# A change to a kernel

A Trainium2 kernel in raw Bass. Each change is traced through the code before it is run; then its result is given, and at the end why.

## The inputs

The reference program's inputs, by name, type and shape:

~~~text
L0_attn_a_x: float32 [4, 1024, 512]
L0_attn_a_Wqkv: float32 [512, 1536]
L0_attn_a_bqkv: float32 [1536]
L0_attn_a_Wo: float32 [512, 512]
L0_attn_a_bo: float32 [512]
L0_attn_b_W_in: float32 [5152, 512]
L0_attn_b_conv_w: float32 [4608, 1, 4]
L0_attn_b_conv_b: float32 [4608]
L0_attn_b_z_bias: float32 [512]
L0_attn_b_D: float32 [32]
L0_attn_b_W_out: float32 [512, 512]
L0_ffn_Wr: float32 [512, 8]
L0_ffn_br: float32 [8]
L0_ffn_Wd: float32 [8, 512, 16]
L0_ffn_bd: float32 [8, 16]
L0_ffn_Wu: float32 [8, 16, 512]
L0_ffn_bu: float32 [8, 512]
~~~

## The kernel

This version passes the check below. Parts that the changes do not touch are left out, as marked.

~~~python
from contextlib import ExitStack
import concourse.bass as bass
from concourse import mybir
F32 = mybir.dt.float32
F32R = mybir.dt.float32r
BF16 = mybir.dt.bfloat16
ALU = mybir.AluOpType
ACT = mybir.ActivationFunctionType
AX = mybir.AxisListType
P = 128
NB = 4
L = 1024
D = 512
TT = L // P
HALF = TT // 2
KT = D // P
HB = 512
# ... lines 18 to 33 left out
NEG = -1.0e30
# ... lines 35 to 39 left out
NH, NS, HD = 32, 64, 16
PAIRS = NH // 2
# ... lines 42 to 44 left out
TAPS = 4
XZ_BANK = [0, 2, 4, 2, 0, 2, 4, 2]
# ... lines 47 to 52 stand in the diff
    def wait(self, eng, n, k):
        eng.wait_ge(self.sem, n * self.per + (k + 1))
class Chain:
    def __init__(self, eng, sem, per, n):
        self.eng, self.sem, self.per, self.n, self.k = eng, sem, per, n, 0
    def done(self, ins):
        self.k += 1
        ins.then_inc(self.sem, 1)
    def wait(self):
        self.eng.wait_ge(self.sem, self.n * self.per + self.k)
    def link(self, ins):
        self.done(ins)
        self.wait()
    def end(self):
        assert self.k == self.per, (self.sem, self.k, self.per)
def bc(ap, axis, n):
    a = ap.unsqueeze(axis)
    s = list(a.shape)
    s[axis] = n
    return a.broadcast_to(s)
def hybrid_layer(nc, x, Wqkv, bqkv, Wo, bo, W_in, conv_w, conv_b, z_bias, Dskip, W_out,
                 Wr, br, Wd, bd, Wu, bu, out):
    with ExitStack() as ctx:
        def sb(name, shape, dt=F32, at=ctx):
            return at.enter_context(nc.sbuf_tensor(name, shape, dt))
        def sem(name):
            return ctx.enter_context(nc.semaphore(name))
        def signal(name, per):
# ... lines 81 to 86 stand in the diff
        with ExitStack() as c2:
            wo = sb("wo", [P, KT, D], at=c2)
# ... lines 89 to 94 left out
        ident = sb("ident", [P, P])
# ... lines 96 to 98 left out
        tri = sb("tri", [P, P])
        after = sb("after", [P, P], F32R)
        onesr = sb("onesr", [P, P], F32R)
        ones = sb("ones", [P, P])
        before = sb("before", [P, E, E])
        halfs = sb("halfs", [P, TT])
        headof = sb("headof", [P, 2])
# ... lines 106 to 117 left out
        stats = sb("stats", [P, TT, 6])
        mv = sb("mv", [P, TT, 2])
# ... lines 120 to 125 stand in the diff
        s_load = sem("s_load")
        s_pre_act = sem("s_pre_act")
# ... lines 128 to 131 left out
        s_pre_st = sem("s_pre_st")
# ... lines 133 to 137 left out
        s_tick = sem("s_tick")
# ... lines 139 to 145 left out
        wv_lo = signal("wv_lo", 1)
# ... lines 147 to 151 left out
        ln_rstd = signal("ln_rstd", 2)
# ... lines 153 to 162 left out
        qkw_lo = signal("qkw_lo", 1)
# ... lines 164 to 166 left out
        vg_done = signal("vg_done", 1)
# ... lines 168 to 178 left out
        o_scaled = signal("o_scaled", 2)
# ... lines 180 to 189 left out
        al_dve = signal("al_dve", TT)
        sp_act = signal("sp_act", 3)
        a_dve = signal("a_dve", 1)
# ... lines 193 to 195 left out
        xzw_lo = signal("xzw_lo", 2 * KT)
        s_xz = [sem(f"s_xz{i}") for i in range(2)]
        xz_pe = signal("xz_pe", 8)
        xz_act = signal("xz_act", 8)
        xz_dve = signal("xz_dve", 8)
        xt_pe = signal("xt_pe", KT)
        xt_act = signal("xt_act", KT)
# ... lines 203 to 205 left out
        cp_pool = signal("cp_pool", 1)
# ... lines 207 to 222 stand in the diff
        dt_act = signal("dt_act", 1)
# ... lines 224 to 230 stand in the diff
        y_mid = signal("y_mid", 1)
        y_dve = signal("y_dve", 1)
        s_ysave = sem("s_ysave")
# ... lines 234 to 239 stand in the diff
        s_ze = sem("s_ze")
        s_zero = sem("s_zero")
# ... lines 242 to 253 stand in the diff
                eng.sem_inc(s.sem, 1)
        def barrier(eng, b):
            eng.sem_inc(s_tick, 1)
            eng.drain().then_inc(s_bar, 1)
            eng.wait_ge(s_bar, b * 5 + 10)
            eng.sem_inc(s_tick, 1)
        def first_barrier(eng):
            eng.drain().then_inc(s_bar, 1)
            eng.wait_ge(s_bar, 5)
            eng.sem_inc(s_tick, 1)
        with ExitStack() as c:
            tiles = sb("tiles", [P, 2, KT, KT * P], at=c)
            arow = sb("arow", [NH, D], at=c)
            afterf = sb("afterf", [P, P], at=c)
# ... lines 268 to 273 stand in the diff
            VG = sb("VG", [P, TT, P], at=c)
            OT = sb("OT", [P, GROUPS, L], at=c)
# ... lines 276 to 305 left out
        with ExitStack() as c:
            with ExitStack() as c2:
                xT = sb("xT", [P, KT, L], at=c2)
                zs = sb("zs", [P, KT, L], at=c2)
# ... lines 310 to 339 stand in the diff
        etmp2 = LM[:, 2:4, :].rearrange("p a c -> p (a c)")
# ... lines 341 to 351 left out
        def _(sp):
# ... lines 353 to 394 left out
            sp.wait_ge(s_pre_bul, 1)
# ... lines 396 to 402 stand in the diff
            with sp.Fori(0, NB) as b:
                for t in range(TT):
                    sp.wait_ge(s_out[t], b * 16 + 16)
                    sp.dma_start(X[:, t, :], x[bass.ds(b, 1), t * P:(t + 1) * P, :].rearrange("a p d -> p (a d)")).then_inc(s_x[t], 16)
                sp.wait_ge(s_bar, b * 5 + 5)
                sp.sem_inc(s_tick, 1)
# ... lines 409 to 432 left out
                    sp.dma_start(win_raw[:, t % 2, 0, 1].rearrange("p k n -> p (k n)"), in_dram[r]).then_inc(s_xz[t % 2], 16)
# ... lines 434 to 439 stand in the diff
                    xz_weights(t)
                for par in range(2):
                    pair_weights(par, par, 1)
                for t in range(2, 2 * KT + 2):
                    xz_pe.wait(sp, b, t - 1)
                    if t < 2 * KT:
# ... lines 446 to 451 stand in the diff
                        sp.sem_inc(s_tick, 1)
                    y_dve.wait(sp, b * PAIRS + j, 1)
                    for c4 in range(4):
                        sp.dma_start(yt[q * 32:(q + 1) * 32, :].rearrange("p (a c l) -> p a c l", a=2, c=4)[:, :, c4, :],
                                     y1[c4 * 32:(c4 + 1) * 32, :, :]).then_inc(s_ysave, 16)
                for last in (False, True):
                    with (sp.Fori(0, KT - 1) if not last else ExitStack()) as i:
                        m_ = KT - 1 if last else i
                        for q in range(4):
                            j = m_ * 4 + q
                            if not (last and q >= 2):
                                bc_pe.wait(sp, b * PAIRS + j, 2)
                                sp.sem_inc(s_tick, 1)
                                for w in range(2):
                                    pair_weights(j + 2, q % 2, w)
# ... lines 467 to 473 stand in the diff
                sp.sem_inc(s_tick, 1)
# ... lines 475 to 484 left out
        def _(pe):
# ... lines 486 to 569 left out
            with pe.Fori(0, NB) as b:
# ... lines 571 to 670 left out
                row_product(lambda dst, k, t0, first, end:
# ... lines 672 to 677 stand in the diff
                    for k in range(KT):
                        i = three(ps[:, 2 + t % 2, 0:WIN], uh[:, k, tok], ul[:, k, tok],
# ... lines 680 to 682 left out
                def decays():
                    a_dve.wait(pe, b, 1)
                    for at, lhs in ((0, after), (WIN, onesr)):
                        for part, src in enumerate((ah, al)):
# ... lines 687 to 698 stand in the diff
                    i.then_inc(xt_pe.sem, 1)
                for t in range(2 * KT):
                    xzw_lo.wait(pe, b, t + 1)
                    if t == 1:
                        al_dve.wait(pe, b, TT)
                    if t >= 3 and t != 2:
                        xz_dve.wait(pe, b, t - 1 if t % 2 else t - 3)
                    for c in range(2):
                        for k in range(KT):
                            i = three(ps[:, XZ_BANK[t] + c, :], win[:, t % 2, 0, 0, k, :], win[:, t % 2, 0, 1, k, :],
                                      uh[:, k, c * HB:(c + 1) * HB], ul[:, k, c * HB:(c + 1) * HB], k == 0, k == KT - 1)
# ... lines 710 to 715 stand in the diff
                    if w == 0 and c == 0:
                        bcw_lo.wait(pe, n, 1)
                    if c == 0 and not first:
                        bc_dve.wait(pe, n - 1, w + 1)
                    for k in range(KT):
                        i = three(ps[:, 2 * w + c, :], win[:, par, w, 0, k, :], win[:, par, w, 1, k, :],
                                  uh[:, k, c * HB:(c + 1) * HB], ul[:, k, c * HB:(c + 1) * HB],
# ... lines 723 to 801 stand in the diff
                        turn_x(KT - 1)
# ... lines 803 to 814 stand in the diff
                            b * 2 + 1, lambda: gate.wait(pe, b, KT - 1), lambda: gate.wait(pe, b, KT))
# ... lines 816 to 818 left out
        def _(act):
# ... lines 820 to 863 left out
            def pair_hi(n, par, occ):
                act.wait_ge(s_bc[par], occ * 32 + 32)
                act.copy(win[:, par, :, 0], win_raw[:, par, :, 1]).then_inc(bcw_hi.sem, 1)
            with act.Fori(0, NB) as b:
# ... lines 868 to 921 left out
                def wide(bank):
                    return ps[:, bank:bank + 2, :].rearrange("p a c -> p (a c)")
                def tokens_of_x(m):
                    xt_pe.wait(act, b, m + 1)
                    act.copy(Xtok[:, :, m * P:(m + 1) * P],
                             wide(6).rearrange("p (c n) -> p c n", c=NC)).then_inc(xt_act.sem, 1)
                for t in range(2 * KT):
# ... lines 929 to 933 left out
                    else:
                        if t >= 2:
                            xz_dve.wait(act, b, t - 1)
                        act.activation(etmp, wide(XZ_BANK[t]), ACT.Exp, scale=-1.0, bias=nzb[:, m:m + 1]).then_inc(s_ze, 1)
                        act.wait_ge(s_ze, b * KT + (m + 1))
                        act.activation(etmp, etmp, ACT.Identity, bias=1.0).then_inc(xz_act.sem, 1)
                    if t == 1:
# ... lines 941 to 946 stand in the diff
                        xz_hi(t + 2)
                    elif t % 2 == 0:
                        pair_hi(b * PAIRS, 0, b * 8)
                def tap(n, par, w):
                    if w == 0:
                        cp_pool.wait(act, n, 1)
                    bc_pe.wait(act, n, w + 1)
                    act.activation((Bt, Ct)[w][:, par, :], wide(2 * w), ACT.Identity, scale=cpt[:, par, w, TAPS - 1:TAPS],
                                   bias=cpt[:, par, w, TAPS:TAPS + 1]).then_inc(bc_act.sem, 1)
# ... lines 956 to 990 stand in the diff
                        tokens_of_x(KT - 1)
                for last in (False, True):
                    with (act.Fori(0, PAIRS // 2 - 1) if not last else ExitStack()) as i_:
                        j2 = PAIRS // 2 - 1 if last else i_
# ... lines 995 to 1002 left out
        def _(dve):
# ... lines 1004 to 1108 left out
            def wide(bank):
                return ps[:, bank:bank + 2, :].rearrange("p a c -> p (a c)")
            def pair_lo(n, par):
                bcw_hi.wait(dve, n, 1)
                dve.tensor_tensor(win[:, par, :, 1], win_raw[:, par, :, 1], win[:, par, :, 0].bitcast(F32),
                                  ALU.subtract).then_inc(bcw_lo.sem, 1)
            with dve.Fori(0, NB) as b:
# ... lines 1116 to 1184 left out
                dve.tensor_scalar(a_raw[:, :, :], a_raw[:, :, :], 0.0, -1.0, ALU.max, ALU.mult).then_inc(s_ma, 1)
                dve.wait_ge(s_ma, b * 3 + 1)
                dve.tensor_tensor(a_f[:, :, :], a_raw[:, :, :], a_abs[:, :, :], ALU.subtract).then_inc(s_ma, 1)
                dve.wait_ge(s_ma, b * 3 + 2)
# ... lines 1189 to 1194 stand in the diff
                                                     dst[:, k:L], ALU.mult, ALU.add)
# ... lines 1196 to 1238 stand in the diff
                    if ahead:
                        conv_pair(n + 1, 1 - par, 1)
                bcw_lo.wait(dve, b * PAIRS, 1)
# ... lines 1242 to 1244 left out
                def gate_tile(m, n):
                    dve.wait_ge(s_ysave, n * 64 + 128)
                    one = slice(m, m + 1) if isinstance(m, int) else bass.ds(m, 1)
# ... lines 1248 to 1258 left out
                    dve.tensor_tensor(tile(gl), zm, tile(gh).bitcast(F32), ALU.subtract).then_inc(gate.sem, 1)
                for last in (False, True):
                    with (dve.Fori(0, KT - 1) if not last else ExitStack()) as i_:
# ... lines 1262 to 1268 stand in the diff
                        gate_tile(m, b * PAIRS + m * 4 + 3)
# ... lines 1270 to 1273 left out
        def _(pool):
# ... lines 1275 to 1277 left out
            for dst, value in fills:
                a = dst[tuple(slice(None) for _ in dst.shape)]
# ... lines 1280 to 1285 stand in the diff
            def select(dst, pattern, cm, base, op, fill):
                return pool.affine_select(out=dst, in_=dst, compare_op=op, fill=fill, base=base,
                                          pattern=pattern, channel_multiplier=cm)
            select(ident[:, :], [[-1, P]], 1, 0, ALU.not_equal, 1.0).then_inc(s_const, 1)
# ... lines 1290 to 1293 left out
            select(afterf[:, :], [[-1, P]], 1, 0, ALU.is_gt, 0.0).then_inc(s_mask, 1)
            pool.wait_ge(s_mask, len(fills) + 1)
            pool.tensor_copy(after[:, :], afterf[:, :])
# ... lines 1297 to 1302 stand in the diff
                    pool.wait_ge(s_pre_ca, n * 2 + 5)
# ... lines 1304 to 1307 left out
            def until(sig, n, k):
                sig.wait(pool, n, k)
                pool.sem_inc(s_tick, 1)
            def inverse_roots(n):
                for h in range(2):
                    until(ln_var, n, h + 1)
                    hs = slice(h * HALF, (h + 1) * HALF)
# ... lines 1315 to 1320 left out
            with pool.Fori(0, NB) as b:
# ... lines 1322 to 1374 left out
                pool.sem_inc(s_tick, 1)
                def taps_of(n, j, par):
                    pool.tensor_copy(cpt[:, par, 0, :], conv[:, bass.ds(j + KT, 1), :].rearrange("p a k -> p (a k)"))
                    pool.tensor_copy(cpt[:, par, 1, :], conv[:, bass.ds(j + KT + PAIRS, 1), :].rearrange("p a k -> p (a k)")
# ... lines 1379 to 1410 stand in the diff
                        i = pool.tensor_scalar(SB_[:, 1:NC, h, :], Sc[:, h * HD:(h + 1) * HD, 0:NC - 1].rearrange("p q c -> p c q"),
                                               headof[:, h:h + 1], None, ALU.mult)
                    i.then_inc(st_pool.sem, 1)
                    keep(2)
                    keep(3)
                taps_of(b * PAIRS, 0, 0)
                until(xt_act, b, KT)
                for last in (False, True):
                    with (pool.Fori(0, PAIRS // 2 - 1) if not last else ExitStack()) as i_:
                        j2 = PAIRS // 2 - 1 if last else i_
# ... lines 1421 to 1448 left out
~~~

## The check

Each version is built for the chip and then run in the instruction-level simulator with its race detector on. The run must end, and the outputs must be finite and agree with the reference within bounds. A version can fail by a data race, a semaphore race, a deadlock, NaN or inf, wrong values, a read of memory that it has not written, or a refusal by the build. The simulator fills memory that was never written with NaN and refuses most reads of bytes that still belong to an earlier tile.

## Change 1, to the kernel above

~~~diff
--- before.py
+++ after.py
@@ -47,6 +47,9 @@
 NC = L // P
 EPS = 1e-5
 WIN = 256
+GRID = 3072.0
+CROWS = 4 + 4 * 2 * NC
+SEG_BANK = [6, 7, 7, 4]
 class Signal:
     def __init__(self, sem, per):
         self.sem, self.per = sem, per
@@ -81,6 +84,9 @@
             return Signal(sem(name), per)
         in_dram = nc.dram_tensor("in_t", (CONV_TILES + KT, P, KT * P), F32, kind="Internal").ap()
         wout_dram = nc.dram_tensor("wout_t", (P, KT * D), F32, kind="Internal").ap()
+        grid_dram = nc.dram_tensor("grid_t", (CROWS, 2 * L), F32, kind="Internal").ap()
+        cum_dram = nc.dram_tensor("cum_t", (PAIRS, 4, 2 * NC, P), F32, kind="Internal").ap()
+        ed_dram = nc.dram_tensor("ed_t", (NH, NC, P), F32, kind="Internal").ap()
         X = sb("X", [P, TT, D])
         uh = sb("uh", [P, KT, L], F32R)
         ul = sb("ul", [P, KT, L], F32R)
@@ -120,6 +126,7 @@
         veps = sb("veps", [P, TT])
         rstd = sb("rstd", [P, TT])
         xh = sb("xh", [P, 2, D])
+        sl = [sb(f"sl{i}", [CROWS, P], F32R) for i in range(2)]
         ps = ctx.enter_context(nc.psum_tensor("ps", [P, 8, HB], F32))
         s_const = sem("s_const")
         s_mask = sem("s_mask")
@@ -207,16 +214,22 @@
         bc_pe = signal("bc_pe", 2)
         bc_act = signal("bc_act", 2)
         bc_dve = signal("bc_dve", 2)
-        ar_pool = signal("ar_pool", 1)
-        cd_act = signal("cd_act", 1)
+        xd_pool = signal("xd_pool", 1)
+        cm_dve = signal("cm_dve", 1)
+        cm_pe = signal("cm_pe", 1)
+        cm_act = signal("cm_act", 1)
+        cm_low = signal("cm_low", 1)
+        ed_in = signal("ed_in", 1)
+        ed_act = signal("ed_act", 1)
+        s_cumw = sem("s_cumw")
+        s_grid = sem("s_grid")
+        s_cum = [sem(f"s_cum{i}") for i in range(2)]
+        s_ed = [sem(f"s_ed{i}") for i in range(2)]
         xp_pool = signal("xp_pool", 1)
-        seg_pool = signal("seg_pool", 4)
         sel_pool = signal("sel_pool", 4)
         st_pool = signal("st_pool", 1)
         bt_pe = signal("bt_pe", 2)
         bt_act = signal("bt_act", 2)
-        ed_pe = signal("ed_pe", 1)
-        ed_act = signal("ed_act", 1)
         ds_pe = signal("ds_pe", 1)
         ds_act = signal("ds_act", 1)
         dt_pe = signal("dt_pe", 1)
@@ -224,7 +237,7 @@
         scan = signal("scan", 1)
         seg_pe = signal("seg_pe", 4)
         seg_act = signal("seg_act", 4)
-        g_pe = signal("g_pe", 4)
+        g_pe = signal("g_pe", 2)
         m_dve = signal("m_dve", 4)
         yb_pe = signal("yb_pe", 1)
         ya_pe = signal("ya_pe", 1)
@@ -234,6 +247,8 @@
         s_ma = sem("s_ma")
         s_xzc = sem("s_xzc")
         s_bcc = [sem(f"s_bcc{w}") for w in range(2)]
+        s_grid_pool = sem("s_grid_pool")
+        s_grain = sem("s_grain")
         s_gate = sem("s_gate")
         s_kone = sem("s_kone")
         s_bias = sem("s_bias")
@@ -242,12 +257,12 @@
         gate = signal("gate", KT)
         SIGNALS_OF = {
             "vector": [wout_lo, bcw_lo, ln_var, ln_xh, ln_lo, v_done, w_add, pj_lo, a_max, o_copied, o_rec, z_dve, g_in, g_w, u_add,
-                       al_dve, a_dve, xz_dve, bc_dve, scan, m_dve, y_mid, y_dve, gate],
+                       al_dve, a_dve, cm_dve, cm_low, ed_in, xz_dve, bc_dve, scan, m_dve, y_mid, y_dve, gate],
             "scalar": [wout_hi, wv_hi, qkw_hi, xzw_hi, bcw_hi, ln_hi, pj_hi, m_act, ex, g_exp, t_act, sp_act, dc_act, xz_act, xt_act, bc_act,
-                       bt_act, ed_act, ds_act, dt_act, seg_act, cd_act],
-            "gpsimd": [wv_lo, qkw_lo, xzw_lo, ln_rstd, vg_done, o_scaled, cp_pool, ar_pool, xp_pool, seg_pool, sel_pool, st_pool],
+                       bt_act, cm_act, ed_act, ds_act, dt_act, seg_act],
+            "gpsimd": [wv_lo, qkw_lo, xzw_lo, ln_rstd, vg_done, o_scaled, cp_pool, xd_pool, xp_pool, sel_pool, st_pool],
             "tensor": [ln_tp, v_pe, w_pe, pj, a_pe, m_pe, st_pe, pv, z_pe, t_pe, u_pe, al_pe, dc_pe,
-                       xz_pe, xt_pe, bc_pe, bt_pe, ed_pe, ds_pe, dt_pe, seg_pe, g_pe, yb_pe, ya_pe],
+                       xz_pe, xt_pe, bc_pe, bt_pe, cm_pe, ds_pe, dt_pe, seg_pe, g_pe, yb_pe, ya_pe],
         }
         def start(eng, name):
             for s in SIGNALS_OF[name]:
@@ -268,6 +283,7 @@
             wdf = sb("wdf", [P, KT, ZC], at=c)
             buf = sb("buf", [3 * E, D], at=c)
             bul = sb("bul", [3 * E, D], F32R, at=c)
+            grid = sb("grid", [CROWS, 2 * L], at=c)
             rows = X[:, :, :].rearrange("p (a k) d -> p a k d", a=2)
         with ExitStack() as c:
             V = sb("V", [P, TT, D], at=c)
@@ -310,30 +326,37 @@
             gh = sb("gh", [P, KT, L], F32R, at=c)
             gl = sb("gl", [P, KT, L], F32R, at=c)
             Xtok = sb("Xtok", [P, NC, D], at=c)
-            Bt = sb("Bt", [P, 2, L], at=c)
-            Ct = sb("Ct", [P, 2, L], at=c)
-            CD = sb("CD", [P, NC, 2, P], at=c)
             with ExitStack() as c2:
                 a_raw = sb("a_raw", [P, NC, NH], at=c2)
                 a_abs = sb("a_abs", [P, NC, NH], at=c2)
+                a_f = sb("a_f", [P, NC, NH], at=c2)
+                ah = sb("ah", [P, NC, NH], F32R, at=c2)
+                al = sb("al", [P, NC, NH], F32R, at=c2)
+                a_up = sb("a_up", [P, NC, NH], at=c2)
+                a_1 = sb("a_1", [P, NC, 2, PAIRS], at=c2)
+                a_2 = sb("a_2", [P, NC, 2, PAIRS], at=c2)
+            with ExitStack() as c2:
+                sb("a_room", [P, L], at=c2)
+                sb("a_room2", [P, L], at=c2)
+                cums = sb("cums", [P, 4, 2 * P], F32R, at=c2)
+                cum2 = sb("cum2", [P, 2 * P], at=c2)
+                edx = sb("edx", [P, 2 * P], at=c2)
+                eds = sb("eds", [P, 2 * P], at=c2)
+            Bt = sb("Bt", [P, 2, L], at=c)
+            Ct = sb("Ct", [P, 2, L], at=c)
             BT = sb("BT", [P, NC, P], at=c)
             LM = sb("LM", [P, 4, HB], at=c)
-            segh = sb("segh", [P, 2, HB], F32R, at=c)
-            segl = sb("segl", [P, 2, HB], F32R, at=c)
+            sg = [sb(f"sg{i}", [CROWS, 2 * L], F32R, at=c) for i in range(2)]
             cpt = sb("cpt", [P, 2, 2, TAPS + 1], at=c)
             XP = sb("XP", [P, NC, 2, 2, HD], at=c)
             xd = sb("xd", [P, NC, 2, HD], at=c)
-            arep = sb("arep", [P, NC, 2, HD], at=c)
             E0 = sb("E0", [P, 2, HD, NC], at=c)
-            edec = sb("edec", [P, 2, P], at=c)
+            edec = sb("edec", [P, 2, 2, P], at=c)
             dS = sb("dS", [P, 2, P], at=c)
             dT = sb("dT", [P, 2 * HD, NC], at=c)
             Sc = dS[:, :, :].rearrange("p a t -> p (a t)").rearrange("p (q c) -> p q c", c=NC)
             SB_ = sb("SB", [P, NC, 2, HD], at=c)
             y1 = sb("y1", [P, 2, P], at=c)
-            a_f = sb("a_f", [P, NC, NH], at=c)
-            ah = sb("ah", [P, NC, NH], F32R, at=c)
-            al = sb("al", [P, NC, NH], F32R, at=c)
             dec = sb("dec", [P, NC, NH], at=c)
             etot = sb("etot", [P, NC, NH], at=c)
         etmp = LM[:, 0:2, :].rearrange("p a c -> p (a c)")
@@ -396,7 +419,9 @@
             sp.dma_start(bu3[2 * E:3 * E, :].bitcast(F32), bul[2 * E:3 * E, :].bitcast(F32)).then_inc(s_pre_st, 16)
             sp.wait_ge(s_pre_act, KT)
             sp.dma_start(wout_dram, wo[:, :, :].rearrange("p k n -> p (k n)")).then_inc(s_pre_st, 16)
-            sp.wait_ge(s_pre_st, 16 * 2)
+            sp.wait_ge(s_grid_pool, 5)
+            sp.dma_start(grid_dram, grid[:, :]).then_inc(s_pre_st, 16)
+            sp.wait_ge(s_pre_st, 16 * 3)
             first_barrier(sp)
             for t in range(TT):
                 sp.sem_inc(s_out[t], 16)
@@ -434,6 +459,35 @@
                 def pair_weights(j, par, w):
                     sp.dma_start(win_raw[:, par, w, 1].rearrange("p k n -> p (k n)"),
                                  in_dram[bass.ds(j + (KT + w * PAIRS), 1)].rearrange("a p f -> p (a f)")).then_inc(s_bc[par], 16)
+                def store_decays():
+                    cm_low.wait(sp, b, 1)
+                    for c4 in range(4):
+                        for h in range(2):
+                            rows_ = slice(c4 * NH + h * PAIRS, c4 * NH + (h + 1) * PAIRS)
+                            sp.dma_start(cum_dram.rearrange("j r (h e f) t -> j r h f e t", h=2, f=4)[:, :, h, c4],
+                                         cums[rows_, :, :].bitcast(F32).rearrange("p r (e t) -> p r e t", e=2)).then_inc(s_cumw, 16)
+                    ed_act.wait(sp, b, 1)
+                    for c4 in range(4):
+                        for h in range(2):
+                            rows_ = slice(c4 * NH + h * PAIRS, c4 * NH + (h + 1) * PAIRS)
+                            sp.dma_start(ed_dram.rearrange("(j h) (e f) t -> j h f e t", h=2, f=4)[:, h, c4],
+                                         eds[rows_, :].rearrange("p (e t) -> p e t", e=2)).then_inc(s_cumw, 16)
+                def pair_cums(j, par):
+                    one = bass.ds(j, 1)
+                    for g in range(2):
+                        at = g * (2 + 4 * NC)
+                        sp.dma_start(sg[par][at:at + 2, :].bitcast(F32),
+                                     cum_dram[one, 2 * g:2 * g + 2, :, :].rearrange("j r k t -> (j r) (k t)")).then_inc(s_cum[par], 16)
+                        sp.dma_start(sl[par][at + 2:at + 2 + 4 * NC, :].bitcast(F32),
+                                     cum_dram[one, 2 * g:2 * g + 2, :, :].rearrange("j r k t -> (j r k) t")).then_inc(s_cum[par], 16)
+                def pair_decay(j, par):
+                    two = bass.ds(j * 2, 2)
+                    for c4 in range(4):
+                        for h in range(2):
+                            at = c4 * 32 + h * HD
+                            src = ed_dram[bass.ds(j * 2 + h, 1), :, :].rearrange("h (e f) t -> h f e t", f=4)[:, c4]
+                            sp.dma_start(edec[at:at + HD, par, :, :],
+                                         src.rearrange("h e t -> (h e) t").partition_broadcast(HD)).then_inc(s_ed[par], 16)
                 for par in range(2):
                     sp.wait_ge(s_pre_out[par], 5 * 16)
                 for t in range(2):
@@ -446,6 +500,17 @@
                         xz_weights(t)
                     else:
                         pair_weights(t - 2 * KT, t % 2, 0)
+                    if t == 2:
+                        for par in range(2):
+                            sp.dma_start(sg[par][:, :].bitcast(F32), grid_dram).then_inc(s_grid, 16)
+                    if t == 4:
+                        store_decays()
+                    if t == 6:
+                        sp.wait_ge(s_cumw, b * 256 + 256)
+                        sp.wait_ge(s_grid, b * 32 + 32)
+                        pair_cums(0, 0)
+                        for par in range(2):
+                            pair_decay(par, par)
                 def save_y(j, q):
                     if q == 0:
                         gate.wait(sp, b, m_)
@@ -467,7 +532,11 @@
                             elif q == 2:
                                 bc_pe.wait(sp, b * PAIRS + j, 2)
                                 sp.dma_start(wout_raw, wout_dram.rearrange("p (k n) -> p k n", k=KT)).then_inc(s_wout, 16)
+                            if not (last and q == 3):
+                                pair_cums(j + 1, (q + 1) % 2)
                             save_y(j, q)
+                            if not (last and q >= 2):
+                                pair_decay(j + 2, q % 2)
                 sp.wait_ge(s_ysave, b * (PAIRS * 64) + (PAIRS * 64 + 64))
                 w_pe.wait(sp, b * 2 + 1, TT)
                 first_weights()
@@ -672,6 +741,8 @@
                             pe.matmul(dst, OT[:, k, t0:t0 + P], wo[:, k, :], start=first, stop=end),
                             b * 2, lambda: o_scaled.wait(pe, b * 8 + 5, 2), lambda: o_scaled.wait(pe, b * 8 + 7, 2))
                 experts(b * 4 + 1, b * 2)
+                def quarter(c):
+                    return slice((c % 4) * 32, (c % 4 + 1) * 32), slice((c // 4) * P, (c // 4 + 1) * P)
                 def decay_logits(t, tok):
                     if t >= 2:
                         al_dve.wait(pe, b, t - 1)
@@ -687,12 +758,21 @@
                             i = pe.matmul(ps[:, 6, at:at + NC * NH], lhs[:, :], src[:, :, :].rearrange("p c h -> p (c h)"),
                                           start=(part == 0), stop=(part == 1))
                     i.then_inc(dc_pe.sem, 1)
+                def sums():
+                    cm_dve.wait(pe, b, 1)
+                    for k, src in enumerate((a_1, a_2)):
+                        for c in range(NC):
+                            rows_, cols = quarter(c)
+                            i = pe.matmul(ps[rows_, 7, cols.start + k * 2 * P:cols.stop + k * 2 * P], src[:, c, :, :].rearrange("p h j -> p (h j)"), tri[:, :],
+                                          start=True, stop=True)
+                    i.then_inc(cm_pe.sem, 1)
                 def turn_x(t):
                     xz_dve.wait(pe, b, 2 * t + 2)
                     if t >= 1:
                         xt_act.wait(pe, b, t)
                     else:
                         dc_act.wait(pe, b, 1)
+                        ed_in.wait(pe, b, 1)
                     for c in range(NC):
                         i = pe.transpose(ps[:, 6 + c // 4, (c % 4) * P:(c % 4 + 1) * P],
                                          xT[:, t, c * P:(c + 1) * P], ident[:, :])
@@ -710,6 +790,7 @@
                     i.then_inc(xz_pe.sem, 1)
                     if t == 1:
                         decays()
+                        sums()
                     elif t >= 2 and t % 2 == 0:
                         turn_x(t // 2 - 1)
                 def project_half(n, occ, par, w, c, first=False):
@@ -723,79 +804,74 @@
                                   k == 0, k == KT - 1)
                     if c:
                         i.then_inc(bc_pe.sem, 1)
-                def quarter(c):
-                    return slice((c % 4) * 32, (c % 4 + 1) * 32), slice((c // 4) * P, (c // 4 + 1) * P)
-                def mix(n, par, ahead):
+                def mix(n, par, ahead, occ):
                     def project_ahead(w, c):
                         if ahead is not None:
                             project_half(n + 1, ahead, 1 - par, w, c)
                     def segment(q):
-                        seg_pool.wait(pe, n, q + 1)
-                        if q == 1:
-                            ed_act.wait(pe, n, 1)
-                        if q >= 2:
-                            seg_act.wait(pe, n, q - 1)
-                        for part, src in enumerate((segh, segl)):
-                            i = pe.matmul(ps[:, 4 + 3 * (q % 2), :], after[:, :],
-                                          src[:, q % 2, :], start=(part == 0), stop=(part == 1))
-                        i.then_inc(seg_pe.sem, 1)
-                    def inner(q):
                         if q == 0:
-                            cd_act.wait(pe, n, 1)
-                        if q == 1:
+                            pe.wait_ge(s_cum[par], occ * 64 + 64)
+                        elif q == 1:
+                            bt_act.wait(pe, n, 2)
+                        elif q == 2:
+                            seg_act.wait(pe, n, 2)
+                        else:
                             dt_act.wait(pe, n, 1)
-                        if q >= 2:
-                            m_dve.wait(pe, n, q - 1)
-                        for c in (2 * q, 2 * q + 1):
-                            i = pe.matmul(ps[:, 5 + q % 2, (c % 2) * WIN:(c % 2 + 1) * WIN], Bt[:, par, c * P:(c + 1) * P],
-                                          CD[:, c, :, :].rearrange("p h t -> p (h t)"), start=True, stop=True)
+                        at = (q % 2) * L + (q // 2) * HB
+                        pe.matmul(ps[:, SEG_BANK[q], :], sl[par][:, :], sg[par][:, at:at + HB],
+                                  start=True, stop=True).then_inc(seg_pe.sem, 1)
+                    def inner(half):
+                        if half == 0:
+                            bc_dve.wait(pe, n, 2)
+                            seg_act.wait(pe, n, 1)
+                        else:
+                            m_dve.wait(pe, n, 2)
+                        for k in range(4):
+                            tok = slice((half * 4 + k) * P, (half * 4 + k + 1) * P)
+                            for h in range(2):
+                                hs = slice(h * NS, (h + 1) * NS)
+                                i = pe.matmul(ps[:, 5 + h, k * P:(k + 1) * P], Bt[hs, par, tok], Ct[hs, par, tok],
+                                              start=True, stop=True)
                         i.then_inc(g_pe.sem, 1)
                     project_ahead(0, 0)
                     bc_dve.wait(pe, n, 1)
                     y_dve.wait(pe, n, 0)
                     for c in range(NC):
-                        i = pe.transpose(ps[:, 4 + c // 4, (c % 4) * P:(c % 4 + 1) * P], Bt[:, par, c * P:(c + 1) * P], ident[:, :])
+                        i = pe.transpose(ps[:, 4 + 3 * (c // 4), (c % 4) * P:(c % 4 + 1) * P], Bt[:, par, c * P:(c + 1) * P], ident[:, :])
                         if c % 4 == 3:
                             i.then_inc(bt_pe.sem, 1)
-                    ar_pool.wait(pe, n, 1)
+                    segment(0)
+                    project_ahead(0, 1)
+                    bt_act.wait(pe, n, 2)
+                    xd_pool.wait(pe, n, 1)
                     for c in range(NC):
                         rows_, cols = quarter(c)
-                        i = pe.matmul(ps[rows_, 7, cols], arep[:, c, :, :].rearrange("p h q -> p (h q)"), tri[:, :], start=True, stop=True)
-                    i.then_inc(ed_pe.sem, 1)
-                    project_ahead(0, 1)
-                    bt_act.wait(pe, n, 2)
-                    for c in range(NC):
-                        rows_, cols = quarter(c)
-                        i = pe.matmul(ps[rows_, 6, cols], xd[:, c, :, :].rearrange("p h q -> p (h q)"), BT[:, c, :], start=True, stop=True)
+                        i = pe.matmul(ps[rows_, 4, cols], xd[:, c, :, :].rearrange("p h q -> p (h q)"), BT[:, c, :], start=True, stop=True)
                     i.then_inc(ds_pe.sem, 1)
-                    segment(0)
                     inner(0)
                     segment(1)
-                    project_ahead(1, 0)
                     ds_act.wait(pe, n, 1)
                     for a in range(2):
-                        i = pe.transpose(ps[:, 6, a * P:(a + 1) * P], dS[:, a, :], ident[:, :])
+                        i = pe.transpose(ps[:, 4, (2 + a) * P:(3 + a) * P], dS[:, a, :], ident[:, :])
                     i.then_inc(dt_pe.sem, 1)
+                    project_ahead(1, 0)
                     segment(2)
+                    segment(3)
                     inner(1)
-                    segment(3)
-                    inner(2)
-                    inner(3)
                     project_ahead(1, 1)
-                    seg_act.wait(pe, n, 3)
+                    seg_act.wait(pe, n, 4)
                     st_pool.wait(pe, n, 1)
                     for c in range(NC):
                         rows_, cols = quarter(c)
                         i = pe.matmul(ps[rows_, 4, cols], SB_[:, c, :, :].rearrange("p h q -> p (h q)"), Ct[:, par, c * P:(c + 1) * P], start=True, stop=True)
                     i.then_inc(yb_pe.sem, 1)
-                    seg_act.wait(pe, n, 4)
                     m_dve.wait(pe, n, 4)
                     xp_pool.wait(pe, n, 1)
                     for c in range(NC):
                         rows_, cols = quarter(c)
                         for h in range(2):
                             i = pe.matmul(ps[rows_, 7, cols], XP[:, c, h, :, :].rearrange("p g q -> p (g q)"),
-                                          LM[:, c // 2, ((c % 2) * 2 + h) * P:((c % 2) * 2 + h + 1) * P], start=(h == 0), stop=(h == 1))
+                                          LM[:, (c // 4) * 2 + h, (c % 4) * P:(c % 4 + 1) * P], start=(h == 0), stop=(h == 1))
                     i.then_inc(ya_pe.sem, 1)
                 for w in range(2):
                     if w:
@@ -803,12 +879,14 @@
                         xz_dve.wait(pe, b, 2 * KT)
                     for c in range(2):
                         project_half(b * PAIRS, b * 8, 0, w, c, first=True)
+                xt_act.wait(pe, b, KT)
+                pe.sem_inc(s_tick, 1)
                 for last in (False, True):
                     with (pe.Fori(0, PAIRS // 2 - 1) if not last else ExitStack()) as i_:
                         j2 = PAIRS // 2 - 1 if last else i_
                         for par in range(2):
                             n = b * PAIRS + j2 * 2 + par
-                            mix(n, par, None if last and par else b * 8 + j2 + par)
+                            mix(n, par, None if last and par else b * 8 + j2 + par, b * 8 + j2)
                 wout_lo.wait(pe, b, 1)
                 row_product(lambda dst, k, t0, first, end:
                             three(dst, gh[:, k, t0:t0 + P], gl[:, k, t0:t0 + P], woh[:, k, :], wol[:, k, :], first, end),
@@ -941,6 +1019,14 @@
                         dc_pe.wait(act, b, 1)
                         act.activation(dec[:, :, :].rearrange("p c h -> p (c h)"), ps[:, 6, 0:NC * NH], ACT.Exp)
                         act.activation(etot[:, :, :].rearrange("p c h -> p (c h)"), ps[:, 6, WIN:WIN + NC * NH], ACT.Exp).then_inc(dc_act.sem, 1)
+                        cm_pe.wait(act, b, 1)
+                        act.copy(cums[:, 0, :], ps[:, 7, 0:2 * P])
+                        act.copy(cums[:, 2, :], ps[:, 7, 2 * P:4 * P])
+                        act.copy(cum2[:, :], ps[:, 7, 2 * P:4 * P]).then_inc(cm_act.sem, 1)
+                    elif t == 2:
+                        ed_in.wait(act, b, 1)
+                        act.activation(eds[:, :], edx[:, :], ACT.Exp).then_inc(ed_act.sem, 1)
+                        tokens_of_x(m - 1)
                     elif t >= 2 and t % 2 == 0:
                         tokens_of_x(m - 1)
                     if t + 2 < 2 * KT:
@@ -956,35 +1042,29 @@
                 def mix(n, par, ahead, later):
                     for a in range(2):
                         bt_pe.wait(act, n, a + 1)
-                        act.copy(BT[:, a * 4:(a + 1) * 4, :], ps[:, 4 + a, :].rearrange("p (c n) -> p c n", c=4)).then_inc(bt_act.sem, 1)
-                    ed_pe.wait(act, n, 1)
-                    act.activation(edec[:, :, :].rearrange("p a t -> p (a t)"), ps[:, 7, 0:2 * P], ACT.Exp).then_inc(ed_act.sem, 1)
-                    bc_dve.wait(act, n, 2)
-                    for h in range(2):
-                        i = act.activation(CD[:, :, h, :], Ct[:, par, :].rearrange("p (c t) -> p c t", t=P),
-                                           ACT.Copy, scale=headof[:, h:h + 1])
-                    i.then_inc(cd_act.sem, 1)
+                        act.copy(BT[:, a * 4:(a + 1) * 4, :], ps[:, 4 + 3 * a, :].rearrange("p (c n) -> p c n", c=4)).then_inc(bt_act.sem, 1)
+                    def segment(q):
+                        seg_pe.wait(act, n, q + 1)
+                        act.activation(LM[:, q, :], ps[:, SEG_BANK[q], :], ACT.Exp).then_inc(seg_act.sem, 1)
+                    segment(0)
+                    if later is not None:
+                        pair_hi(n + 2, par, later)
                     if ahead:
                         tap(n + 1, 1 - par, 0)
                     ds_pe.wait(act, n, 1)
-                    act.copy(dS[:, :, :].rearrange("p a t -> p (a t)"), ps[:, 6, 0:2 * P]).then_inc(ds_act.sem, 1)
-                    def segment(q):
-                        seg_pe.wait(act, n, q + 1)
-                        act.activation(LM[:, q, :], ps[:, 4 + 3 * (q % 2), :], ACT.Exp).then_inc(seg_act.sem, 1)
-                    segment(0)
+                    act.copy(dS[:, :, :].rearrange("p a t -> p (a t)"), ps[:, 4, 0:2 * P]).then_inc(ds_act.sem, 1)
                     segment(1)
                     dt_pe.wait(act, n, 1)
                     for a in range(2):
                         i = act.copy(dT[:, :, a * 4:(a + 1) * 4].rearrange("p q f -> p f q"),
-                                     ps[:, 6, a * P:(a + 1) * P].rearrange("p (f q) -> p f q", f=4))
+                                     ps[:, 4, (2 + a) * P:(3 + a) * P].rearrange("p (f q) -> p f q", f=4))
                     i.then_inc(dt_act.sem, 1)
-                    if later is not None:
-                        pair_hi(n + 2, par, later)
                     segment(2)
                     segment(3)
                     if ahead:
                         tap(n + 1, 1 - par, 1)
                 pair_hi(b * PAIRS + 1, 1, b * 8)
+                act.wait_ge(s_cumw, b * 256 + 256)
                 for w in range(2):
                     tap(b * PAIRS, 0, w)
                     if w == 0:
@@ -1189,6 +1269,13 @@
                 dve.tensor_copy(ah[:, :, :], a_f[:, :, :]).then_inc(s_ma, 1)
                 dve.wait_ge(s_ma, b * 3 + 3)
                 dve.tensor_tensor(al[:, :, :], a_f[:, :, :], ah[:, :, :].bitcast(F32), ALU.subtract).then_inc(a_dve.sem, 1)
+                def by_pair(a):
+                    return a[:, :, :].rearrange("p c (j h) -> p c h j", h=2)
+                dve.tensor_scalar(a_up[:, :, :], a_f[:, :, :], GRID, None, ALU.add).then_inc(s_grain, 1)
+                dve.wait_ge(s_grain, b * 2 + 1)
+                dve.tensor_scalar(a_1[:, :, :, :], by_pair(a_up), -GRID, None, ALU.add).then_inc(s_grain, 1)
+                dve.wait_ge(s_grain, b * 2 + 2)
+                dve.tensor_tensor(a_2[:, :, :, :], by_pair(a_f), a_1[:, :, :, :], ALU.subtract).then_inc(cm_dve.sem, 1)
                 def taps(dst, src, par_of, ticks, sig):
                     for k in range(1, TAPS):
                         i = dve.scalar_tensor_tensor(dst[:, k:L], src[:, 0:L - k], par_of(TAPS - 1 - k),
@@ -1196,43 +1283,62 @@
                         if k < TAPS - 1:
                             ticks.link(i)
                     i.then_inc(sig.sem, 1)
+                def low_sums():
+                    cm_act.wait(dve, b, 1)
+                    dve.tensor_tensor(cums[:, 1, :], ps[:, 7, 0:2 * P], cums[:, 0, :].bitcast(F32), ALU.subtract)
+                    dve.tensor_tensor(cums[:, 3, :], cum2[:, :], cums[:, 2, :].bitcast(F32), ALU.subtract).then_inc(cm_low.sem, 1)
+                    dve.tensor_tensor(edx[:, :], ps[:, 7, 0:2 * P], cum2[:, :], ALU.add).then_inc(ed_in.sem, 1)
                 ch = Chain(dve, s_xzc, 12, b)
                 for t in range(2 * KT):
                     m = t // 2
                     xz_act.wait(dve, b, t + 1)
                     if t % 2:
                         taps(xT[:, m, :], wide(XZ_BANK[t]), lambda k: conv[:, m, k:k + 1], ch, xz_dve)
+                        if t == 1:
+                            low_sums()
                     else:
                         ch.link(dve.reciprocal(etmp2, etmp))
                         dve.scalar_tensor_tensor(zs[:, m, :], wide(XZ_BANK[t]), zb[:, m:m + 1], etmp2,
                                                  ALU.add, ALU.mult).then_inc(xz_dve.sem, 1)
                 ch.end()
+                def conv_tap(n, par, w, k):
+                    if k == 1:
+                        bc_act.wait(dve, n, w + 1)
+                    else:
+                        dve.wait_ge(s_bcc[w], n * 2 + (k - 1))
+                    dst, at = (Bt, Ct)[w], TAPS - 1 - k
+                    dve.scalar_tensor_tensor(dst[:, par, k:L], wide(2 * w)[:, 0:L - k], cpt[:, par, w, at:at + 1],
+                                             dst[:, par, k:L], ALU.mult, ALU.add).then_inc(
+                                                 bc_dve.sem if k == TAPS - 1 else s_bcc[w], 1)
                 def conv_pair(n, par, w):
-                    ch = Chain(dve, s_bcc[w], 2, n)
-                    bc_act.wait(dve, n, w + 1)
-                    taps((Bt, Ct)[w][:, par, :], wide(2 * w), lambda k: cpt[:, par, w, k:k + 1], ch, bc_dve)
-                    ch.end()
-                def mix(n, par, ahead, later):
+                    for k in range(1, TAPS):
+                        conv_tap(n, par, w, k)
+                def mix(n, par, occ, ahead, later):
                     def masked(q):
-                        g_pe.wait(dve, n, q + 1)
+                        g_pe.wait(dve, n, q // 2 + 1)
                         sel_pool.wait(dve, n, q + 1)
                         dve.tensor_tensor(LM[:, q, :], ps[:, 5 + q % 2, :], LM[:, q, :], ALU.mult).then_inc(m_dve.sem, 1)
+                    if later:
+                        pair_lo(n + 2, par)
+                    masked(0)
                     if ahead:
-                        conv_pair(n + 1, 1 - par, 0)
-                    masked(0)
+                        conv_tap(n + 1, 1 - par, 0, 1)
+                    masked(1)
                     dt_act.wait(dve, n, 1)
                     xp_pool.wait(dve, n, 1)
                     dve.tensor_tensor_scan(Sc[:, :, :].rearrange("p q c -> p (q c)"), E0[:, :, :, :].rearrange("p h q c -> p (h q c)"),
                                            dT[:, :, :].rearrange("p q c -> p (q c)"), 0.0, ALU.mult, ALU.add).then_inc(scan.sem, 1)
-                    masked(1)
+                    if ahead:
+                        conv_tap(n + 1, 1 - par, 0, 2)
                     masked(2)
-                    if later:
-                        pair_lo(n + 2, par)
                     masked(3)
+                    if ahead:
+                        conv_tap(n + 1, 1 - par, 0, 3)
                     yb_pe.wait(dve, n, 1)
+                    dve.wait_ge(s_ed[par], occ * 128 + 128)
                     dve.wait_ge(s_ysave, n * 64 + 64)
                     y1f = y1[:, :, :].rearrange("p a t -> p (a t)")
-                    dve.tensor_tensor(y1f, ps[:, 4, 0:2 * P], edec[:, :, :].rearrange("p a t -> p (a t)"), ALU.mult).then_inc(y_mid.sem, 1)
+                    dve.tensor_tensor(y1f, ps[:, 4, 0:2 * P], edec[:, par, :, :].rearrange("p a t -> p (a t)"), ALU.mult).then_inc(y_mid.sem, 1)
                     y_mid.wait(dve, n, 1)
                     ya_pe.wait(dve, n, 1)
                     dve.tensor_tensor(y1f, ps[:, 7, 0:2 * P], y1f, ALU.add).then_inc(y_dve.sem, 1)
@@ -1262,7 +1368,7 @@
                         m = KT - 1 if last else i_
                         for q in range(4):
                             n = b * PAIRS + m * 4 + q
-                            mix(n, q % 2, not (last and q == 3), not (last and q >= 2))
+                            mix(n, q % 2, b * 8 + m * 2 + q // 2, not (last and q == 3), not (last and q >= 2))
                             if last and q == 2:
                                 wout_hi.wait(dve, b, 1)
                                 dve.tensor_tensor(wol, wout_raw, woh[:, :, :].bitcast(F32), ALU.subtract).then_inc(wout_lo.sem, 1)
@@ -1280,6 +1386,9 @@
                 if dst is onesr:
                     a = a.bitcast(F32)
                 pool.memset(a, value).then_inc(s_mask, 1)
+            pool.memset(grid[:, :], 0.0).then_inc(s_grid_pool, 1)
+            for par in range(2):
+                pool.memset(sl[par][:, :].bitcast(F32), 1.0)
             pool.memset(wdr[:, :, 2 * ZC:].bitcast(F32), 0.0)
             pool.memset(waw[:, :, 2 * NH:].bitcast(F32), 0.0)
             pool.wait_ge(s_mask, len(fills))
@@ -1297,6 +1406,10 @@
             select(headof[:, 0:1], [[0, 1]], -1, NS - 1, ALU.is_ge, 0.0)
             select(headof[:, 1:2], [[0, 1]], 1, -NS, ALU.is_ge, 0.0)
             select(before[:, :, :], [[1, E], [-1, E]], 0, 0, ALU.is_gt, 0.0).then_inc(s_const, 1)
+            blocks = grid[:, :].rearrange("p (k t) -> p k t", t=P)
+            for i in range(4):
+                pool.wait_ge(s_grid_pool, i + 1)
+                select(blocks, [[-1, 2 * NC], [0, P]], 1, -(2 + 2 * NC * i + 2 * (i // 2)), ALU.not_equal, -1.0).then_inc(s_grid_pool, 1)
             with pool.Fori(0, 5) as i:
                 for par in range(2):
                     n = i * 2 + par
@@ -1379,32 +1492,19 @@
                                      ).then_inc(cp_pool.sem, 1)
                 def mix(n, j, par):
                     two = bass.ds(j * 2, 2)
-                    until(yb_pe, n, 0)
-                    pool.tensor_copy(arep[:, :, :, :], bc(a_f[:, :, two], 3, HD))
+                    until(ds_pe, n, 0)
                     pool.tensor_tensor(xd[:, :, :, :], Xtok[:, :, bass.ds(j * 2 * HD, 2 * HD)].rearrange("p c (h q) -> p c h q", h=2),
-                                       bc(dec[:, :, two], 3, HD), ALU.mult).then_inc(ar_pool.sem, 1)
-                    def segment(q):
-                        if q >= 2:
-                            until(seg_pe, n, q - 1)
-                        for k, (dst, src) in enumerate(((segh, ah), (segl, al))):
-                            i = pool.tensor_tensor(dst[:, q % 2, :].rearrange("p (c h t) -> p c h t", c=2, h=2),
-                                                   bc(src[:, 2 * q:2 * q + 2, two].bitcast(F32), 3, P),
-                                                   bc(bc(tri[:, :], 1, 2), 1, 2), ALU.mult)
-                        i.then_inc(seg_pool.sem, 1)
+                                       bc(dec[:, :, two], 3, HD), ALU.mult).then_inc(xd_pool.sem, 1)
                     def keep(q):
                         until(seg_act, n, q + 1)
                         v = LM[:, q, :].rearrange("p (c t) -> p c t", t=P)
                         pool.affine_select(out=v, in_=v, compare_op=ALU.is_ge, fill=0.0, base=0,
                                            pattern=[[0, 4], [1, P]], channel_multiplier=-1).then_inc(sel_pool.sem, 1)
-                    segment(0)
-                    segment(1)
                     until(ya_pe, n, 0)
                     for h in range(2):
                         pool.tensor_copy(XP[:, :, h, h, :], Xtok[:, :, bass.ds(j * 2 * HD + h * HD, HD)])
                     pool.tensor_copy(E0[:, :, :, :], bc(etot[:, :, two].rearrange("p c h -> p h c"), 2, HD)).then_inc(xp_pool.sem, 1)
-                    segment(2)
                     keep(0)
-                    segment(3)
                     keep(1)
                     until(scan, n, 1)
                     for h in range(2):
~~~

### Trace

1. The diff, in order.
   - Constants: CROWS = 4 + 64 = 68, SEG_BANK = [6,7,7,4].
   - DRAM scratch `grid_dram`, `cum_dram`, `ed_dram`; `sl` in SBUF, [68,128] twice.
   - Semaphores: `ar_pool`, `cd_act`, `seg_pool`, `ed_pe` go; `cm_*`, `xd_pool`, `ed_in`, `s_cumw`, `s_grid`, `s_cum`, `s_ed`, `s_grid_pool`, `s_grain` come; `g_pe` goes from 4 to 2. SIGNALS_OF follows.
   - SBUF: `grid` in the prelude; the a_* tensors and `cums`/`edx`/`eds` share addresses with Bt/Ct; CD, segh, segl and arep go; `sg` comes; `edec` doubles.
   - SP: grid store, `store_decays`, `pair_cums`, `pair_decay`.
   - PE: `sums`, new segment and inner, new banks.
   - ACT: `cums` copies, `eds`, new mix order. DVE: grid split, `low_sums`, `conv_tap` interleave. Pool: grid selects, shorter mix.

2. Overlap of a_* and Bt. Eight tensors of 8*32*4 = 1024 B make 8192 B. `a_room` and `a_room2` are 4096 B each, so `cums` starts at 8192, and cums, cum2, edx and eds (4096+3*1024) end at 15360. Bt is 8192 B, over a_*; Ct spans 8192 to 16384, over the sums. Does a tap overwrite live data? ACT runs `act.wait_ge(s_cumw, b*256+256)` before the first tap. `store_decays` issues 8+8 DMAs of 16 = 256 per batch. PE's reads of ah, al, a_1 and a_2 end before `cm_pe`, which ACT waited on. DVE's reads of a_f end before `cm_dve`, earlier still. Closed.

3. SBUF growth: sg 16 KiB, edec +1, sl +1, against CD 8, segh/segl 8, arep 1 and a_f/ah/al 3. No growth in the main phase. The prelude gains 8 KiB for `grid`.

4. Grid content. Selects use p - k - base = 0 with base 2, 18, 36, 52, giving rows 2–33 and 36–67 the value -1 on their block. `s_grid_pool`: memset 1, four chained selects to 5; SP waits 5. `s_pre_st` has three stores and waits 48. sg rows 0:2 and 34:36 get cum[t]; sl keeps 1.0 there from the Pool memset, ahead of `first_barrier`. sl rows 2:34 and 36:68 get cum[s]. The product is cum[t]-cum[s] over four parts. Before: `after` (u > s) times a*tri (u <= t), the same sum for t >= s.

5. Layout. `by_pair` gives head = 2j+h, row c4*32+h*16+j, column e*128. cum_dram k = h*8+e*4+f, so sg column = h*1024+c*128+t. Segment q reads (q%2)*L+(q//2)*512: h = q%2, chunks from 4*(q//2). LM for ya is indexed (c//4)*2+h, and inner writes bank 5+h. All agree. ed_dram rows (2j+h), broadcast to 16 partitions at c4*32+h*16, match y's rows.

6. Counts. `pair_cums` is 4 DMAs = 64; par 0 and par 1 each occur 8 times a batch, and PE waits occ*64+64 with occ = b*8+j2. `pair_decay` is 8 DMAs = 128; DVE occ = b*8+m*2+q//2. First, for `pair_cums`: j=0 at t==6, j=1 in iteration 0. Last: pair_cums(15) at q=2, none at q=3; decays stop at j+2=15. `s_grid` is 32 per batch. `s_bcc`: taps 1 and 2 increment, waits n*2+1 and n*2+2. Closed.

7. DMA reuse. pair_cums(j+1) overwrites the buffers of j-1; SP waited y_dve(j-1) in save_y, which follows every segment of j-1. pair_decay(j+2) follows save_y(j), after DVE read edec of j. Reads of the DRAM scratch follow `s_cumw`, and the grid has its own wait. A full count means landed data, as the Trainium skill's DMA page states. Closed.

8. PSUM in the xz phase. `sums` writes bank 7 after `cm_dve`; ACT copies after `cm_pe`; DVE reads after `cm_act`; turn_x(0) waits `ed_in` before banks 6 and 7. DVE's low_sums sits after tap t=1, which needs xz_act 2, incremented before ACT's new block. No cycle. `eds` at t=2 waits `ed_in`, ready by then.

9. PSUM in mix.
   - Bank 4: BT half, ds after bt_act 2, dT after ds_act, segment 3 after dt_act, yb after seg_act 4.
   - Bank 7: BT half, segment 1 after bt_act 2, segment 2 after seg_act 2, ya after seg_act 4.
   - Bank 6: segment 0 after y_dve(n,0), inner after seg_act 1, second inner after m_dve 2.
   - Bank 5: inner only, with m_dve 2 and y_dve.
   The batch's first transposes follow xt_act KT. Inner uses row tiles 0 and 64: can they meet in a bank? The Trainium skill on PSUM forbids different row tiles from accessing one bank at the same time; here h=0 goes to bank 5 and h=1 to bank 6. Closed.

10. Deadlock in mix. DVE blocks on pair_lo(n+2): ACT's pair_hi follows segment 0, and SP issues those weights after bc_pe(n,2) and save_y(n-1), both behind it. DVE conv_tap(n+1,0,1) sits between masked(0) and masked(1) and needs ACT tap 0, which needs project_ahead(0,1), already issued. keep(1) needs segment 1, after ds; PE supplies it without m_dve. inner(1) needs masked(1); masked(1) needs keep(1). Pool's scan wait follows keep(1), and DVE scans after masked(1). It moves.

11. Removed waits. xd is written after `ds_pe(n,0)`, its only reader. E0 and XP wait `ya_pe(n,0)`; scan n-1 precedes m_dve 4, which precedes ya. SB_ is rewritten after scan n, past yb n-1. LM is rewritten after seg_pe n, which follows y_dve n-1. Closed.

12. Could exp overflow? For t < s the argument is now positive: up to the sum of 127 softplus values, and around 0.7 each reaches about 89, near exp's fp32 limit. `affine_select` fills those places with 0.0 by selection, before `masked`, which waits `sel_pool`; no inf is multiplied. Whether an intermediate inf arises or is refused depends on data not printed. This stays open.

13. sg's and cums' earlier tenants lie in lines left out; the grid DMA follows xz_pe 1. Nothing printed contradicts it.

14. Forecast: a pass is likelier. The riskiest new access is Ct over `cums`/`eds`, closed by `act.wait_ge(s_cumw, b * 256 + 256)`. The remaining risk is the transient exp of step 12.

Verdict before the run: it passes the check (chance of passing: 66 in 100).

### Result

The version produced NaN or inf.

~~~text
NonfiniteError: dt.float32@ps_set+3072:[[4096, 128], [1, 512]]_acted has 67 nonfinite elements, 0.10223388671875%
~~~

## Trying a fix

Step 12 found it. Offset 3072 is bank 6, `SEG_BANK[0]`; the 512-wide `ACT.Exp` of segment 0 gave 67 nonfinite of 65536. All four segments need exponents capped at 0 before `Exp`; `keep` comes too late. Mending ACT's `segment` covers them all.

~~~diff
--- before.py
+++ after.py
@@ -250,4 +250,5 @@
         s_grid_pool = sem("s_grid_pool")
         s_grain = sem("s_grain")
+        s_clamp = sem("s_clamp")
         s_gate = sem("s_gate")
         s_kone = sem("s_kone")
@@ -1046,5 +1047,7 @@
                     def segment(q):
                         seg_pe.wait(act, n, q + 1)
-                        act.activation(LM[:, q, :], ps[:, SEG_BANK[q], :], ACT.Exp).then_inc(seg_act.sem, 1)
+                        act.activation(LM[:, q, :], ps[:, SEG_BANK[q], :], ACT.Relu, scale=-1.0).then_inc(s_clamp, 1)
+                        act.wait_ge(s_clamp, n * 4 + (q + 1))
+                        act.activation(LM[:, q, :], LM[:, q, :], ACT.Exp, scale=-1.0).then_inc(seg_act.sem, 1)
                     segment(0)
                     if later is not None:
~~~

`Relu` of the negated difference, then `Exp` with scale -1.0, gives exp(min(x, 0)): never above 1, and unchanged where t >= s. `s_clamp` starts at 0 and gains four per pair, so `n * 4 + (q + 1)` counts exactly. LM is written no earlier than before, and `seg_act` still follows the bank's read. One more semaphore, `Relu` support and a numerical or race fault hidden behind the overflow are the remaining risks; a pass is likelier. Chance of passing: 76 in 100.

The patched version passed the check.

The run confirms that capping the exponent before `Exp` clears the message; the patched version was not run on a chip. The patch cures the fault at its source and keeps the change whole, at the price of a second activation, a semaphore and a wait per segment. "unchanged where t >= s" holds only up to rounding: a difference rounded above 0 is capped too. A negative mask added to the exponent ahead of `Exp` would also serve.

## Why change 1 failed

A difference of cumulative sums is nonpositive only on the side that is kept; on the masked side it grows with the decays between the two tokens. Earlier, `after` times `tri` made an empty sum there, so exp gave 1. The check's NaN-or-inf rule reaches an activation's result, not only the outputs. By the code, the later select kept these infs from a chip's output; the chip was not run.

The trace in hindsight. Step 12 found the place, asked "Could exp overflow?", and left it open: "depends on data not printed". Step 14 then forecast a pass, with that exp as the remaining risk. The check's own list counts "NaN or inf" as a failure without limiting it to the outputs, so the select that follows was no ground for a pass. The size could be estimated: 127 steps at softplus(0), 0.693, already reach 88.0 against a limit near 88.7, so a head with a slightly larger mean overflows. The step had its own figure of 89, "near exp's fp32 limit".

Step 4 compared old and new exponents only "for t >= s". The other triangle is where they differ, 0 against a positive sum. Step 12 noted the positive argument but did not set it against the earlier kernel's 0, which could not overflow. Its reasoning that no inf is multiplied holds. The byte totals of step 2, the grid bases of step 4 and the semaphore counts of step 6 hold as well, and the patched version leaves them as they were.

To carry over. When a masked sum inside exp is replaced by a difference of cumulative sums, compute the exponent's range over the entries masked only afterwards. An inf there fails a check on intermediates even if a later select discards it.
